# A change to a kernel

A Trainium2 kernel in raw Bass for eight cores. Each change is traced through the code before it is run; then its result is given, and at the end why.

## The inputs

From the reference program:

~~~python
kernel_name = 'mk_seq_postln_d1_jaxref_4096_a33fb0'
def setup_inputs(seed: int = 0):
    np.random.seed(seed)
    _w = jnp.asarray
    def _L0_attn_setup():
        import jax, jax.numpy as jnp
        import numpy as np
        BH = 32
        BW = 32
        key = jax.random.key(seed)
        k1, k2, k3, k4 = jax.random.split(key, 4)
        B, S, K, N = (2, 2048, 4096, 4096)
        data = jax.random.normal(k1, (B, S, K), dtype=jnp.float32)
        weight = jax.random.normal(k2, (N, K), dtype=jnp.float32) * 0.02
        bias = jax.random.normal(k3, (N,), dtype=jnp.float32) * 0.02
        Nb, Kb = (N // BH, K // BW)
        block_on = jax.random.uniform(k4, (Nb, Kb)) < 0.3
        mask = jnp.repeat(jnp.repeat(block_on, BH, axis=0), BW, axis=1).astype(jnp.int32)
        return {'data': data, 'mask': mask, 'weight': weight, 'bias': bias}
    _L0_attn_in = _L0_attn_setup()
    def _L0_ffn_setup():
        import jax, jax.numpy as jnp
        import numpy as np
        E = 8
        R = 16
        TOP_K = 2
        SCALING = 32.0 / 16.0
        D_IN = 4096
        D_OUT = 4096
        key = jax.random.key(seed)
        ks = jax.random.split(key, 6)
        x = jax.random.normal(ks[0], (4, 2048, D_IN), jnp.float32)
        Wb = jax.random.normal(ks[1], (D_OUT, D_IN), jnp.float32) * 0.02
        bias = jax.random.normal(ks[2], (D_OUT,), jnp.float32) * 0.02
        Wr = jax.random.normal(ks[3], (E, D_IN), jnp.float32) * 0.01
        A = jax.random.normal(ks[4], (E, R, D_IN), jnp.float32) * (1.0 / np.sqrt(D_IN))
        Bm = jax.random.normal(ks[5], (E, D_OUT, R), jnp.float32) * 0.01
        return {'x': x, 'Wb': Wb, 'bias': bias, 'Wr': Wr, 'A': A, 'Bm': Bm}
    _L0_ffn_in = _L0_ffn_setup()
    _d = {
        "L0_attn_data": _L0_attn_in["data"],
        "L0_attn_mask": _L0_attn_in["mask"],
        "L0_attn_weight": _L0_attn_in["weight"],
        "L0_attn_bias": _L0_attn_in["bias"],
        "L0_ffn_Wb": _L0_ffn_in["Wb"],
        "L0_ffn_bias": _L0_ffn_in["bias"],
        "L0_ffn_Wr": _L0_ffn_in["Wr"],
        "L0_ffn_A": _L0_ffn_in["A"],
        "L0_ffn_Bm": _L0_ffn_in["Bm"],
    }
    _x0 = _d["L0_attn_data"]
    _d["L0_attn_data"] = jax.random.normal(jax.random.fold_in(jax.random.key(seed), 1), (4, 4096, 4096), dtype=_x0.dtype)
    del _x0
    return _d
~~~

## The kernel

This version passes the check below. Parts that the changes do not touch are left out, as marked.

~~~python
import contextlib
import numpy as np
import ml_dtypes
import concourse.bass as bass
import concourse.mybir as mybir
from concourse.bass_utils import run_bass_kernel_spmd
F32 = mybir.dt.float32
BF16 = mybir.dt.bfloat16
I32 = mybir.dt.int32
AX = mybir.AxisListType.X
ALU = mybir.AluOpType
AF = mybir.ActivationFunctionType
BF = ml_dtypes.bfloat16
D = 4096
KT = D // 128
T = 2048
TW = 512
# ... lines 18 to 26 left out
NST = 4
NXR = 4
NSQ = 2
NO = 4
GRP = 4
DIR = 4
GROUPS_OF = {1: 12, 2: 10}
HALF = KT // 2
def make_steps():
    u = [(0, n, tc, 0) for tc in range(4) for n in range(GRP)]
    u += [(0, n, tc, 0) for n in range(GRP, KT - GRP) for tc in range(4)]
    u += [(0, n, tc, 0) for tc in (0, 1) for n in range(KT - GRP, KT)]
    u += [(0, n, tc, 0) for n in range(KT - GRP, KT) for tc in (2, 3)]
    for ph, c in ((1, 0), (2, 2)):
        u += [(ph, n, c, 0) for n in range(GRP)]
        u += [(ph, n, c + 1, 0) for n in range(GRP)]
        end = GRP + 2 * GROUPS_OF[ph]
        for n in range(GRP, end, 2):
            u += [(ph, n, c, 1), (ph, n, c, 2)]
            if n > GRP:
# ... lines 47 to 54 left out
STEPS = make_steps()
NSTEPS = len(STEPS)
STEP_NO = {u: i + 1 for i, u in enumerate(STEPS)}
HEAD = NTC * GRP
L1_UNITS = 128
def choose_banks():
    banks = []
    for i, (ph, n, tc, k) in enumerate(STEPS):
        if i < HEAD:
            banks.append(i % NB + NB * (i // GRP % 2))
        elif ph == 0 or (k == 0 and n < GRP and ph == 1):
            banks.append(i % NB)
        elif k == 0 and n < GRP:
            banks.append((1, 2, 0)[(n + GRP * (tc % 2)) % 3])
        elif k == 0:
            m = 2 * (n - GRP - 2 * GROUPS_OF[ph]) + tc % 2
            banks.append((0, 2, 0, 3, 1, 2, 0, 3)[m])
        elif k in (1, 4, 6, 7):
            banks.append((n - GRP) // 2 % 2)
# ... lines 74 to 77 left out
WHOLE, PART, REST = 0, 1, 2
def make_events():
    ev = []
    for i, (ph, n, tc, k) in enumerate(STEPS):
        b = BANK[i]
        ev += {0: [(i, WHOLE, ph, n, tc, b, 0)],
               1: [(i, PART, ph, n, tc, b, 0)],
               2: [(i, REST, ph, n, tc, b, 0)],
               3: [(i, REST, ph, n, tc + 1, b, 1)],
               4: [(i, WHOLE, ph, n + 1, tc, b, 0)],
               5: [],
               6: [(i, PART, ph, n, tc + 1, b, 1)],
               7: [(i, PART, ph, n + 1, tc + 1, b, 0),
                   (i, REST, ph, n + 1, tc + 1, 3, 0)]}[k]
    return ev
EVENTS = make_events()
NEV = len(EVENTS)
FREE = []
for _i in range(NSTEPS):
    FREE.append(max([0] + [_e + 1 for _e, _v in enumerate(EVENTS)
                           if _v[0] < _i and _v[5] == BANK[_i]]))
OUTS = [(_v[2], _v[3], _v[4], _e + 1) for _e, _v in enumerate(EVENTS)
        if _v[1] != PART]
NOUT = len(OUTS)
NO_OF = {_o[:3]: _i + 1 for _i, _o in enumerate(OUTS)}
OUT_OF_EVENT = {_o[3]: _i for _i, _o in enumerate(OUTS)}
def group_end(ph):
    return GRP + 2 * GROUPS_OF[ph] - 2
def group_no(ph, n):
    return (n - GRP) // 2 + (GROUPS_OF[1] if ph == 2 else 0)
NSPILL = NO_OF[(2, group_end(2) + 1, 2)]
TURN0 = NO_OF[(2, 0, 2)] - 1
TURN_IN = {}
for _o in range(TURN0, NOUT):
    _s = EVENTS[OUTS[_o][3] - 1][0]
    _late = 2 if STEPS[_s][3] or OUTS[_o][1] == 0 else 1
# ... lines 114 to 124 stand in the diff
CLEAR_AT[12] = GRP
CLEAR_AT.update({108: KT - 4, 110: KT - 3, 112: KT - 2, 114: KT - 1})
NORM_AT = {}
for _p in range(16):
    NORM_AT.setdefault((118, 118, 118, 119, 119, 120, 120, 121, 121, 122, 122,
                        123, 123, 124, 124, 124)[_p], []).append((0, _p))
for _p in range(7):
    NORM_AT.setdefault((126, 126, 126, 127, 127, 128, 128)[_p], []
# ... lines 133 to 148 stand in the diff
NSTG = 4
BACK = 4
def tile_no(ph, n):
    return ph * KT + n
FIFTH = GRP
EXTRA = 3 * KT - DIR - 1
QT = 4
QW = KT // QT
SLOT, PREV, LOADS = {}, {}, {}
for _i in range(3 * KT):
    if _i in (FIFTH, EXTRA):
        SLOT[_i] = NW + (_i == FIFTH)
    elif _i >= 3 * KT - DIR:
        SLOT[_i] = _i - (3 * KT - DIR)
    else:
        SLOT[_i] = (_i - (_i > FIFTH)) % NW
    _same = [_j for _j in range(_i) if SLOT[_j] == SLOT[_i]]
    PREV[_i] = _same[-1] if _same else None
    LOADS[_i] = len([_j for _j in _same if _j > FIFTH]) + 1
# ... lines 168 to 170 left out
for _i, (_ph, _n, _tc, _k) in enumerate(STEPS):
    LAST_OF_TILE[tile_no(_ph, _n + (_k in (4, 5, 7)))] = _i + 1
def build_program():
    nc = bass.Bass("TRN2", target_bir_lowering=False,
                   dynamic_dma_scratch_size=8192)
    def dram_in(name, shape, dt=F32):
        return nc.dram_tensor(name, shape, dt, kind="ExternalInput").ap()
# ... lines 178 to 185 left out
    am = dram_in("am", [128, KT * ER])
    out = nc.dram_tensor("out", [2, KT, 128, TW], F32,
                         kind="ExternalOutput").ap()
# ... lines 189 to 196 stand in the diff
    selm = np.zeros((128, E), dtype=np.float32)
    for j in range(4):
        selm[32 * j:32 * j + E] = np.eye(E, dtype=np.float32)
    selc = nc.inline_tensor(selm, name="selc").ap()
    with contextlib.ExitStack() as st:
        sem = lambda name: st.enter_context(nc.semaphore(name))
# ... lines 203 to 214 left out
        astg = [ovA[:, i * 1024:(i + 1) * 1024].bitcast(F32) for i in range(NO)]
# ... lines 216 to 220 left out
        fstg = [ovB[:, 2048 + i * TW:2048 + (i + 1) * TW] for i in range(NSTG)]
# ... lines 222 to 224 left out
        S1 = sbuf("S1", [128, T], F32)
        S2 = sbuf("S2", [128, T], F32)
# ... lines 227 to 229 left out
        rstd = ln[:, 2 * TW:3 * TW]
        nmr = ln[:, 3 * TW:4 * TW]
# ... lines 232 to 261 left out
        half = lambda S, j: S[:, j * TW:(j + 1) * TW]
        part = {1: [ovB[:, 2048 + i * 1024:2048 + (i + 1) * 1024].bitcast(F32)
                    for i in range(2)],
                2: [half(ln, 0), half(ln, 1)]}
        tstg = [ln[:, i * 256:(i + 1) * 256].bitcast(BF16) for i in range(4)]
        tstg += [lgT[:, i * 256:(i + 1) * 256].bitcast(BF16) for i in range(2)]
# ... lines 268 to 274 stand in the diff
        pstA = psum("pstA")
        pstB = psum("pstB")
        banks = pm + [ph_, plog, pstA, pstB]
# ... lines 278 to 280 left out
        def wblk(i, kt):
            if i == EXTRA:
# ... lines 283 to 287 left out
        def xsum(ph, k, kt, tiles=1):
# ... lines 289 to 291 left out
        sums4 = [S[:, j * TW:(j + 1) * TW] for S in (S1, S2) for j in (0, 1)]
        def fstage(g):
# ... lines 294 to 297 left out
            if r < 8:
                return astg[r - 4]
# ... lines 300 to 303 left out
        s_x = [[sem(f"s_x{tc}_{p}") for p in range(8)] for tc in range(2)]
        s_x += [[sem(f"s_x{tc}_{p}") for p in range(4)] for tc in (2, 3)]
        x_sem = lambda tc, p: s_x[tc][p if tc < 2 else p // 2]
        x_full = lambda tc: 16 if tc < 2 else 32
        s_r = [[sem(f"s_r{tc}_{p}") for p in range(8)] for tc in range(2)]
        s_w = [sem(f"s_w{i}") for i in range(NW + 1)]
        s_wq = [[sem(f"s_wq{i}_{k}") for k in range(QT)]
                for i in range(FIFTH + 1)]
        s_mask = [sem(f"s_mask{i}") for i in range(2)]
# ... lines 313 to 319 stand in the diff
        s_zero = sem("s_zero")
        s_mred = sem("s_mred")
        s_wm = sem("s_wm")
        s_unit = sem("s_unit")
# ... lines 324 to 331 left out
        s_rstd = sem("s_rstd")
        s_x1 = sem("s_x1")
# ... lines 334 to 343 left out
        s_fin = sem("s_fin")
        s_turn = sem("s_turn")
        s_tc = sem("s_tc")
        s_tst = [sem(f"s_tst{i}") for i in range(7)]
# ... lines 348 to 353 stand in the diff
        s_fv = sem("s_fv")
        s_nmt = sem("s_nmt")
# ... lines 356 to 364 left out
        def yblock(b, q_):
            return ytok(2 + b // 4, 4 * q_, 4).rearrange(
# ... lines 367 to 375 left out
        def _(g):
# ... lines 377 to 381 left out
                    g.dma_start(mstg[h], mask[n, :, h * 2048:(h + 1) * 2048]
                                ).then_inc(s_mask[h], 16)
# ... lines 384 to 391 stand in the diff
                    g.dma_start(lorax[:, :], wb[n, :, KT * 128:WT * 128]
                                ).then_inc(s_w[NW], 16)
                    return
                if PREV[i] is not None:
                    g.wait_ge(s_unit, LAST_OF_TILE[PREV[i]])
# ... lines 397 to 402 left out
            def load_parts(n):
                dst = wfifth if n == FIFTH else wt[SLOT[n]]
                for k in range(QT):
                    c = slice(k * QW * 128, (k + 1) * QW * 128)
                    g.dma_start(dst[:, c], w0[n, :, c]).then_inc(s_wq[n][k], 16)
# ... lines 408 to 429 left out
            for n in range(GRP + 1, KT):
# ... lines 431 to 436 left out
            def sums(no):
                ph, n, tc, ev = OUTS[no - 1]
                sl = slice(tc * TW, (tc + 1) * TW)
                g.wait_ge(s_evict, ev)
                g.wait_ge(s_s1, no - 1)
                g.tensor_tensor(S1[:, sl], S1[:, sl],
                                stg[(no - 1) % NST][:, :], ALU.add
                                ).then_inc(s_s1, 1)
                g.wait_ge(s_sq, no)
                g.wait_ge(s_s2, no - 1)
                g.tensor_tensor(S2[:, sl], S2[:, sl],
                                sq[(no - 1) % NSQ][:, :], ALU.add
                                ).then_inc(s_s2, 1)
# ... lines 450 to 456 stand in the diff
            slots_free[EXTRA] = STEP_NO[(2, group_end(2), 2, 5)]
            order = sorted(slots_free, key=slots_free.get)
            again = False
            for no in POOL_SUMS:
                step_no = EVENTS[OUTS[no - 1][3] - 1][0] + 1
                while order and slots_free[order[0]] <= step_no - (no < 137):
                    load_w(1 + (order[0] - KT) // KT, order[0] % KT)
                    order.pop(0)
                if step_no > STEP_NO[(1, group_end(1), 0, 7)] and not again:
                    load_at_again()
                    again = True
                sums(no)
# ... lines 469 to 475 left out
        def _(sy):
            sy.wait_ge(s_wm, masked(1))
            sy.dma_start(bat[:, :], ba).then_inc(s_const, 16)
            sy.dma_start(bft[:, :], bf_).then_inc(s_const, 16)
            sy.dma_start(ident[:, :], identc).then_inc(s_const, 16)
            sy.dma_start(onesf[:, :], onesc).then_inc(s_const, 16)
            sy.dma_start(sel[:, :], selc).then_inc(s_const, 16)
            def reload(tc):
                sy.wait_ge(s_evict, OUTS[NO_OF[(0, KT - 1, tc)] - 1][3])
                for p in range(8):
                    for kt in range(4 * p, 4 * p + 4):
                        i = NO_OF[(0, kt, tc)] - 1
                        sy.wait_ge(s_spill[i % NST], 16 * (i // NST + 1))
                    sy.dma_start(
                        xpiece(tc, p).rearrange("p (k t) -> p k t", t=TW),
                        rdr[tc, 4 * p:4 * p + 4, :, :].transpose([1, 0, 2])
                    ).then_inc(s_r[tc % 2][p], 16)
            for i in range(L1_UNITS):
                _ph, n, tc, _k = STEPS[i]
                if i >= NXR:
                    sy.wait_ge(s_evict, i - NXR + 1)
                if i % GRP == 0 and i < NTC * GRP:
                    for p in range(8):
                        sy.wait_ge(x_sem(tc, p), x_full(tc))
                o = tc * KT * TW
                for b in range(4):
                    sy.dma_start(
# ... lines 503 to 506 left out
                for c in range(2):
                    if i + 1 - NXR == NO_OF[(0, KT - 1, c)]:
                        reload(c)
            def spilled(ph, n, tc):
# ... lines 511 to 518 stand in the diff
                elif q < NSTG:
# ... lines 520 to 552 stand in the diff
                    if k >= NSTG:
                        sy.wait_ge(s_fin, k - NSTG + 1)
                    else:
                        sy.wait_ge(s_g, 4)
                    sy.dma_start(fstg[k % NSTG], udr[k // KT, k % KT, :, :]
                                 ).then_inc(s_urel[k % NSTG], 16)
# ... lines 559 to 566 stand in the diff
                sy.wait_ge(s_tst[r], 16 * len(
                    [j for j in range(NSPILL - TURN0) if turn_slot(j) == r]))
            for n in range(0, end, BACK):
                for tc in (2, 3):
                    tiles = BACK + (tc == 2 and n + BACK == end)
# ... lines 572 to 579 stand in the diff
                sy.dma_start(outt[b, :, q_ * TW:(q_ + 1) * TW], fstage(g)
                             ).then_inc(s_ot[g % NOT_], 16)
            for r in range(NOT_):
                sy.wait_ge(s_ot[r], 16 * len(range(r, GROUPS, NOT_)))
        @block.tensor
        def _(t):
            def stats(k, tc):
                last = NO_OF[(0 if k < 4 else 1, KT - 1, tc)]
                t.wait_ge(s_s1, last)
                t.wait_ge(s_s2, last)
                if k == 0:
                    t.wait_ge(s_const, 16 * 5)
# ... lines 592 to 598 stand in the diff
                         start=True, stop=True).then_inc(s_st, 1)
            def low_rank(tc):
                t.wait_ge(s_at, 16 if tc < 2 else 32)
                if tc == 0:
                    t.wait_ge(s_wr, 16)
# ... lines 604 to 613 stand in the diff
                mm.then_inc(s_h, 1)
                for kt in range(KT):
                    j = kt % 4
# ... lines 617 to 638 left out
            def lora(i):
                ph, n, tc, _k = STEPS[i]
                t.matmul(banks[BANK[i]][:, :], wblk(tile_no(ph, n), KT),
                         g_t[:, tc * TW:(tc + 1) * TW],
                         start=False, stop=True).then_inc(s_unit, 1)
            def token_sums():
                t.wait_ge(s_s1, NOUT)
                t.wait_ge(s_s2, NOUT)
                for b in range(BLOCKS):
                    o = 2 * TW + b * 128
                    t.matmul(pstA[:, b:b + 1], S1[:, o:o + 128], onesf[:, 0:1],
                             start=True, stop=True)
                    mm = t.matmul(pstA[:, 8 + b:9 + b], S2[:, o:o + 128],
                                  onesf[:, 0:1], start=True, stop=True)
                mm.then_inc(s_st, 1)
            for tc in range(NTC):
# ... lines 655 to 658 left out
                for tiles, pieces in steps:
                    for p in pieces:
                        if 0 in tiles:
                            t.wait_ge(x_sem(tc, p), x_full(tc))
                        for n in tiles:
                            i = tc * GRP + n
# ... lines 665 to 674 left out
                            if p == 7:
                                mm.then_inc(s_unit, 1)
# ... lines 677 to 688 left out
            def product(i):
                ph, n, tc, k = STEPS[i]
# ... lines 691 to 699 left out
                summed = {5: 4, 6: 8, 7: 12, 4: 16}.get(k)
                if (ph, n, k) == (2, GRP, 5):
                    t.wait_ge(s_tc, 5)
                if summed and n == GRP:
                    t.wait_ge(s_t, 16 * (ph - 1) + summed)
                t.wait_ge(s_evict, FREE[i])
                for kt in range(HALF):
# ... lines 707 to 713 left out
                         7: xsum(ph, 3, kt)}[k]
                    mm = t.matmul(bank[:, :], w, x,
                                  start=(kt == 0 and k in (1, 2, 5)),
# ... lines 717 to 723 stand in the diff
                if k in (2, 3, 4, 5):
                    w = {2: wblk(a, KT), 3: dl[group_no(ph, n) % 2][:, :],
# ... lines 726 to 730 left out
                mm.then_inc(s_unit, 1)
            routed = None
            for i, (ph, n, tc, k) in enumerate(STEPS):
# ... lines 734 to 743 left out
                elif ph:
                    j = tile_no(ph, n)
                    t.wait_ge(s_w[SLOT[j]],
                              (32 if j == EXTRA else 16) * LOADS[j])
                t.wait_ge(s_evict, FREE[i])
                bank = banks[BANK[i]]
                for kt in range(KT):
# ... lines 751 to 755 left out
                    if routed and i == routed[1] and kt == 16:
                        by_token(routed[0])
# ... lines 758 to 764 stand in the diff
                    mm.then_inc(s_unit, 1)
                elif n == 1:
# ... lines 767 to 773 left out
            for b in range(BLOCKS):
                tc, o = 2 + b // 4, (b % 4) * 128
                t.wait_ge(s_evict, max(e + 1 for e, v in enumerate(EVENTS)
# ... lines 777 to 790 left out
                t.matmul(acc(b)[:, :], g_t[:, tc * TW + o:tc * TW + o + 128],
                         wtok[:, :, KT * 128:WT * 128],
                         start=False, stop=True).then_inc(s_unit, 1)
        @block.vector
        def _(v):
            vn = [0]
            def step(inst):
                inst.then_inc(s_v, 1)
                vn[0] += 1
                v.wait_ge(s_v, vn[0])
            def sum_mask(n):
# ... lines 802 to 808 left out
                step(v.tensor_scalar(q[n % 2][:, :], bs[:, :], 0.0, None,
                                     ALU.is_gt))
            def clear_weights(n):
                tile = wfifth if n == FIFTH else wt[SLOT[n]]
                parts = QT if n <= FIFTH else 1
                for k in range(parts):
# ... lines 815 to 821 left out
                    for b in range(4):
                        wsl = w[:, :, b * 32:(b + 1) * 32]
                        mm = v.tensor_scalar(wsl, wsl, q[n % 2][:, b:b + 1],
                                             None, ALU.mult)
# ... lines 826 to 831 left out
            def evict(e):
                i, kind, ph, n, tc, b, p = EVENTS[e]
                bank = banks[b][:, :]
                v.wait_ge(s_unit, i + 1)
# ... lines 836 to 839 left out
                if kind == PART:
                    v.wait_ge(s_evict, e)
                    if ph == 2 and n <= GRP + 1:
# ... lines 843 to 849 left out
                dst = stg[o % NST][:, :]
# ... lines 851 to 858 left out
                if kind == REST:
                    v.tensor_tensor(dst, bank, part[ph][p], ALU.add
                                    ).then_inc(s_evict, 1)
                else:
                    v.scalar_tensor_tensor(dst, bank, bias, res, ALU.add,
# ... lines 864 to 869 left out
                if n == 0:
                    v.tensor_copy(S1[:, sl], dst).then_inc(s_s1, 1)
                else:
                    v.tensor_tensor(S1[:, sl], S1[:, sl], dst,
# ... lines 874 to 876 left out
                if n == 0:
                    v.tensor_copy(S2[:, sl], sqr).then_inc(s_s2, 1)
                else:
                    v.tensor_tensor(S2[:, sl], S2[:, sl], sqr,
                                    ALU.add).then_inc(s_s2, 1)
# ... lines 882 to 893 stand in the diff
                        3: (at_(c + 1, hi), at_(c + 1, lo)),
                        4: (at_(c, hi), xsum(ph, 2, lo, 4))}[k]
                if k in (2, 4):
                    v.wait_ge(s_t, 16 * (ph - 1) + j - 3)
                v.tensor_tensor(xsum(ph, k, lo, 4), a, b, ALU.subtract
                                ).then_inc(s_t, 1)
            def quarter(i, h):
                return wt[SLOT[i]][:, h * HALF * 128:(h + 1) * HALF * 128]
            def sum_w(ph, n, m):
                a = tile_no(ph, n)
                g = 5 * group_no(ph, n)
                if m == 1:
                    v.wait_ge(s_w[SLOT[a + 1]], 16 * LOADS[a + 1])
                    v.tensor_tensor(wsum, quarter(a + 1, 0), quarter(a + 1, 1),
                                    ALU.add).then_inc(s_ws, 1)
                    return
                v.wait_ge(s_ws, g + m - 1)
                if m == 2:
                    v.wait_ge(s_w[SLOT[a]], 16 * LOADS[a])
                    v.tensor_tensor(quarter(a + 1, 0), quarter(a, 0),
                                    quarter(a + 1, 0), ALU.subtract
                                    ).then_inc(s_ws, 1)
                elif m == 3:
                    v.tensor_tensor(quarter(a, 0), wsum, quarter(a, 0),
                                    ALU.subtract).then_inc(s_ws, 1)
                elif m == 4:
                    v.tensor_tensor(quarter(a, 1), quarter(a, 1), quarter(a, 0),
                                    ALU.subtract).then_inc(s_ws, 1)
                else:
                    v.tensor_tensor(dl[group_no(ph, n) % 2][:, :],
                                    wblk(a, KT), wblk(a + 1, KT),
                                    ALU.subtract).then_inc(s_ws, 1)
            def variance(k):
                v.wait_ge(s_msq, k + 1)
                step(v.scalar_tensor_tensor(rstd[:, :], pstB[:, :], 1.0 / D,
                                            nmr[:, :], ALU.mult,
                                            ALU.subtract))
                v.tensor_scalar(rstd[:, :], rstd[:, :], 0.0, EPS,
                                ALU.max, ALU.add).then_inc(s_var, 1)
            def scaled_mean(k):
                v.wait_ge(s_rstd, k + 1)
# ... lines 935 to 949 stand in the diff
                    ts, xs,
                    pstB[:, :].unsqueeze(1).broadcast_to([128, 2, TW]),
                    ALU.mult))
                v.tensor_tensor(
                    xs, ts, pstA[:, :].unsqueeze(1).broadcast_to([128, 2, TW]),
                    ALU.subtract).then_inc(s_x1, 1)
                v.wait_ge(s_x1, tc * 16 + p + 1)
# ... lines 957 to 961 left out
            def route(tc):
# ... lines 963 to 968 left out
                step(v.reduce_max(m1[:, :].unsqueeze(2), lg, axis=AX))
# ... lines 970 to 972 left out
                step(v.tensor_scalar(lm[:, :], dlt[:, :], 0.0, -1e30,
                                     ALU.is_ge, ALU.mult))
                step(v.tensor_tensor(lm[:, :], lm[:, :], dlt[:, :], ALU.add))
                step(v.reduce_max(m2[:, :].unsqueeze(2), lm3, axis=AX))
                step(v.tensor_tensor(
# ... lines 978 to 980 left out
                step(v.tensor_tensor(wv[:, :], exr[:, :], msk[:, :], ALU.mult))
                step(v.reduce_sum(smr[:, :].unsqueeze(2), wv3, axis=AX))
                step(v.reciprocal(rsr[:, :], smr[:, :]))
                step(v.scalar_tensor_tensor(
                    wn[:, :].rearrange("p (b e) -> p b e", e=E), wv3, 2.0,
                    wide(rsr), ALU.mult, ALU.mult))
# ... lines 987 to 992 left out
            def weigh(tc):
                v.wait_ge(s_wx, tc + 1)
                v.wait_ge(s_h, tc + 1)
# ... lines 996 to 1011 stand in the diff
                if b == 0:
                    v.wait_ge(s_bl, 16)
                v.scalar_tensor_tensor(yb[b % 2], acc(b)[:, :], 1.0, biasl,
                                       ALU.mult, ALU.add,
                                       accum_out=rs[:, b:b + 1]
                                       ).then_inc(s_evict, 1)
                v.wait_ge(s_evict, no)
            def block_moments(b):
                c = slice(b, b + 1)
                step(v.tensor_scalar(nmt[:, c], rs[:, c], -1.0 / D, tsum[:, c],
                                     ALU.mult, ALU.add))
                step(v.scalar_tensor_tensor(ex[:, c], nmt[:, c], nmt[:, c],
                                            tsum[:, 8 + b:9 + b], ALU.mult,
# ... lines 1025 to 1028 left out
            def finish(g):
                b = g // 8
                v.wait_ge(s_rstd, 7 + b)
                if g >= NOT_:
                    v.wait_ge(s_ot[g % NOT_], 16 * (g // NOT_))
                dst, src = fstage(g), yb[b % 2]
                if g % 8 < TURNS:
                    dst = dst.rearrange("p (n c) -> p n c", c=128)
                    src = yblock(b, g % 8)
                v.tensor_scalar(dst, src, nmt[:, b:b + 1],
# ... lines 1039 to 1056 stand in the diff
                k = STEPS[i][3]
                g = (STEPS[i][1] - GRP) // 2
                if i == 0:
                    for j in range(GRP):
# ... lines 1061 to 1064 left out
                if ph == 1 and n == 0 and tc == 0:
                    normalise(1, 7)
                    copy_logits(0)
                    normalise(1, 8)
                    route(0)
                    normalise(1, 9)
# ... lines 1071 to 1083 stand in the diff
                if ph == 0:
                    if no in SUM_AT:
                        sum_mask(SUM_AT[no])
                    if no in CLEAR_AT:
# ... lines 1088 to 1093 stand in the diff
                        summed[ph] += 1
# ... lines 1095 to 1118 stand in the diff
            v.tensor_scalar(tsum[:, 8:16], pstA[:, 8:16], 1.0 / D, EPS,
                            ALU.mult, ALU.add).then_inc(s_ts, 1)
            v.wait_ge(s_ts, 2)
            v.wait_ge(s_tc, NOUT - TURN0)
            v.wait_ge(s_vt, 16 * 2 * ((group_end(2) + 2) // BACK))
            for b in range(BLOCKS):
                block_evict(b)
                block_moments(b)
                for q_ in range(1, 8, 2):
                    finish(8 * b + q_)
        @block.scalar
        def _(sc):
            from concourse.hw_specs import get_activation_tables
            for idx, (nm, funcs) in enumerate(
                    get_activation_tables(nc.m.arch).items()):
                if nm == "natural_log_exp_and_others":
                    sc.add_instruction(mybir.InstLoadActFuncSet(
# ... lines 1136 to 1138 left out
            def deviation(k):
                sc.wait_ge(s_st, k + 1)
                sc.activation(nmr[:, :], pstA[:, :], AF.Square, scale=1.0 / D
                              ).then_inc(s_msq, 1)
                sc.wait_ge(s_var, k + 1)
                sc.activation(nmr[:, :], rstd[:, :], AF.Ln).then_inc(s_ln, 1)
                sc.wait_ge(s_ln, k + 1)
                sc.activation(pstB[:, :], nmr[:, :], AF.Exp, scale=-0.5)
                sc.activation(rstd[:, :], nmr[:, :], AF.Exp, scale=-0.5
                              ).then_inc(s_rstd, 1)
            def block_deviation(b):
                c = slice(b, b + 1)
                sc.wait_ge(s_evict, NEV + 1 + b)
                if b == 0:
                    sc.wait_ge(s_s2, NOUT)
                sc.activation(sq[0][:, :], yb[b % 2], AF.Square,
                              scale=D ** -0.5, accum_out=rq[:, c]
                              ).then_inc(s_bq, 1)
                sc.wait_ge(s_var, 7 + b)
                sc.activation(rt[:, c], vt[:, c], AF.Ln).then_inc(s_ln, 1)
                sc.wait_ge(s_ln, 7 + b)
                sc.activation(rt[:, c], rt[:, c], AF.Exp, scale=-0.5
                              ).then_inc(s_rstd, 1)
                sc.wait_ge(s_rstd, 7 + b)
                sc.activation(mt[:, c], nmt[:, c], AF.Identity,
                              scale=rt[:, c]).then_inc(s_nmt, 1)
            def finish(g):
                b = g // 8
                sc.wait_ge(s_nmt, b + 1)
                if g >= NOT_:
                    sc.wait_ge(s_ot[g % NOT_], 16 * (g // NOT_))
                sc.activation(fstage(g).rearrange("p (n c) -> p n c", c=128),
# ... lines 1171 to 1173 left out
            def exponentials(tc):
                sc.wait_ge(s_dlt, tc + 1)
                sc.activation(exr[:, :], dlt[:, :], AF.Exp).then_inc(s_exp, 1)
                sc.wait_ge(s_wexp, tc + 1)
                if tc:
                    sc.wait_ge(s_g, tc)
                sc.activation(wx, plog[:, :], AF.Copy).then_inc(s_wx, 1)
            def copy_turned(o):
                _ph, n, tc, _ev = OUTS[o]
                j = o - TURN0
                sc.wait_ge(s_turn, j + 1)
                if o >= NSPILL:
                    sc.wait_ge(s_unit, STEP_NO[(2, group_end(2), 2, 4)])
                    sc.activation(ytok(tc, n, 1), turn_bank(j)[:, :], AF.Copy
                                  ).then_inc(s_tc, 1)
                    return
                r = turn_slot(j)
# ... lines 1191 to 1196 stand in the diff
                              ).then_inc(s_tc, 1)
                sc.wait_ge(s_tc, j + 1)
                sc.dma_start(tdr[tc - 2, :, n * TW:(n + 1) * TW], tstg[r]
                             ).then_inc(s_tst[r], 16)
            for i, (ph, n, tc, ev) in enumerate(OUTS):
                no = i + 1
                if ph and n == 0:
                    exponentials(tc)
                if no in DEV_AT:
                    deviation(DEV_AT[no])
                src = stg[i % NST][:, :]
                sc.wait_ge(s_evict, ev)
                if i >= NSQ:
                    sc.wait_ge(s_s2, i - NSQ + 1)
                sc.activation(sq[i % NSQ][:, :], src,
                              AF.Square).then_inc(s_sq, 1)
                if ph < 2:
                    to = (rdr, udr)[ph]
                    sc.dma_start(to[tc, n, :, :], src
# ... lines 1216 to 1219 left out
            sc.wait_ge(s_vt, 16 * 2 * ((group_end(2) + 2) // BACK))
            for b in range(BLOCKS):
                block_deviation(b)
                for q_ in range(0, 8, 2):
                    finish(8 * b + q_)
    return nc
def kernel(L0_attn_data, L0_attn_mask, L0_attn_weight, L0_attn_bias,
# ... lines 1227 to 1229 left out
    x = f32(L0_attn_data).reshape(NCORES, NTC, TW, D)
# ... lines 1231 to 1236 left out
    common = {
# ... lines 1238 to 1242 left out
        "bl": cont(np.broadcast_to(f32(L0_ffn_bias)[D - DIR * 128:],
# ... lines 1244 to 1258 left out
    shards = [np.concatenate(
        [np.asarray(r["out"]).transpose(0, 3, 1, 2).reshape(2 * TW, D),
         np.asarray(r["outt"]).reshape(2 * TW, D)], axis=0)
        for r in res.results]
    full = np.concatenate(shards, axis=0)
    return full.reshape(L0_attn_data.shape[0], L0_attn_data.shape[1], D)
~~~

## The check

Each version is built for the chip and then run in the instruction-level simulator with its race detector on. The run must end, and the outputs must be finite and agree with the reference within bounds. A version can fail by a data race, a semaphore race, a deadlock, NaN or inf, wrong values, a read of memory that it has not written, or a refusal by the build. The simulator fills memory that was never written with NaN and refuses most reads of bytes that still belong to an earlier tile.

## Change 1, to the kernel above

~~~diff
--- before.py
+++ after.py
@@ -114,11 +114,12 @@
     TURN_IN.setdefault(_s + _late, []).append(_o)
 STATS_STEP = {116: (0, 16), 125: (1, 8),
               STEP_NO[(1, GRP, 0, 6)] - 1: (2, 8),
-              STEP_NO[(1, GRP + 10, 0, 6)] - 1: (3, 8),
-              STEP_NO[(2, 1, 2, 0)] - 1: (4, 16),
-              STEP_NO[(2, GRP + 8, 2, 6)] - 1: (5, 8)}
-DEV_AT = {117: 0, 126: 1, NO_OF[(1, GRP + 1, 1)]: 2, NO_OF[(1, GRP + 11, 1)]: 3,
-          NO_OF[(2, 1, 2)]: 4, NO_OF[(2, GRP + 9, 3)]: 5}
+              STEP_NO[(1, GRP + 22, 0, 6)] - 1: (3, 8),
+              STEP_NO[(2, 2, 2, 0)] - 1: (4, 4),
+              STEP_NO[(2, 3, 2, 0)] - 1: (5, 16)}
+DEV_AT = {117: 0, 126: 1, NO_OF[(1, GRP + 1, 1)]: 2, NO_OF[(1, GRP + 23, 1)]: 3,
+          NO_OF[(2, 2, 2)]: 4, NO_OF[(2, 3, 2)]: 5}
+CHUNK_OF = (0, 1, 2, 3, 1, 0)
 SUM_AT = {4 * n - 4: n for n in range(GRP, KT - GRP)}
 SUM_AT.update({107: KT - 4, 109: KT - 3, 111: KT - 2, 113: KT - 1})
 CLEAR_AT = {4 * n - 2: n for n in range(GRP + 1, KT - GRP)}
@@ -133,16 +134,20 @@
                        ).append((1, _p))
 for _p in range(11, 16):
     NORM_AT.setdefault((129, 129, 129, 130, 130)[_p - 11], []).append((1, _p))
+NORM3_AT = {(1, 28, 0): 2, (1, 26, 1): 1, (1, 27, 0): 1, (1, 28, 1): 2,
+            (1, 29, 0): 3, (1, 29, 1): 3, (1, 30, 0): 2, (1, 30, 1): 2}
+NORM2_GROUPS = range(1, 9)
 X_SUMS_AT = {(1, 3, 0): 4, (1, 0, 1): 2, (1, 1, 1): 2, (1, 2, 1): 4,
-             (1, 3, 1): 4, (2, 1, 2): 4, (2, 2, 2): 4, (2, 3, 2): 4,
-             (2, 1, 3): 2, (2, 2, 3): 2}
-FILL = {2: 1, 4: 1, 6: 2}
-NORM_GROUPS = {1: (1, 2, 3, 4, 6, 7, 8, 9), 2: (0, 1, 2, 3, 5, 6, 7, 8)}
-MOMENT_GROUPS = {(1, 0): 2, (1, 5): 3, (2, 4): 5}
+             (1, 3, 1): 4, (2, 1, 2): 4, (2, 2, 2): 2, (2, 3, 2): 2,
+             (2, 0, 3): 2, (2, 1, 3): 2}
+X_SUMS_FIRST = 4
+FINALS = {1: (1,) * 10, 2: (1,) * 10, 3: (1,) * 10, 4: (1,) * 10,
+          6: (2,) * 4 + (1,) * 6, 7: (1,) * 10}
 POOL_SUMS = [i for i in range(117, 137) if i not in (129, 133)]
 POOL_SUMS += [_i + 1 for _i, (_ph, _n, _tc, _e) in enumerate(OUTS)
-              if _i >= 136 and (STEPS[EVENTS[_e - 1][0]][3]
-                                or (_ph == 2 and 0 < _n < GRP))]
+              if (_ph == 1 and (_n >= KT - GRP
+                               or STEPS[EVENTS[_e - 1][0]][3]))
+              or (_ph == 2 and _n and (_n < GRP or STEPS[EVENTS[_e - 1][0]][3]))]
 BLOCKS = 8
 GROUPS = 8 * BLOCKS
 TURNS = 7
@@ -189,8 +194,8 @@
     outt = nc.dram_tensor("outt", [BLOCKS, 128, D], F32, kind="ExternalOutput").ap()
     rdr = nc.dram_tensor("rdr", [NTC, KT, 128, TW], BF16, kind="Internal").ap()
     udr = nc.dram_tensor("udr", [2, KT, 128, TW], BF16, kind="Internal").ap()
+    x1dr = nc.dram_tensor("x1dr", [KT, 128, TW], BF16, kind="Internal").ap()
     tdr = nc.dram_tensor("tdr", [2, 128, KT * TW], BF16, kind="Internal").ap()
-    x1dr = nc.dram_tensor("x1dr", [2, KT, 128, TW], BF16, kind="Internal").ap()
     identc = nc.inline_tensor(np.eye(128, dtype=BF), name="identc").ap()
     onesc = nc.inline_tensor(np.ones((128, 128), dtype=np.float32),
                              name="onesc").ap()
@@ -268,7 +273,9 @@
         tstg.append(sbuf("tx", [128, TW], BF16)[:, :])
         nstg = [ovA[:, 2048:3072], ovA[:, 3072:4096],
                 half(S1, 2).bitcast(BF16), half(S2, 2).bitcast(BF16)]
-        ostg = [astg[2], astg[3], half(S1, 0), half(S2, 0)]
+        ostg = [astg[2], astg[3], half(S1, 0), half(S2, 0), rstd, nmr]
+        NOS = len(ostg)
+        scale1, shift1 = half(S1, 1), half(S2, 1)
         pm = [psum(f"pm{i}") for i in range(NB)]
         ph_ = psum("ph")
         plog = psum("plog")
@@ -313,7 +320,7 @@
         s_xres = [sem(f"s_xres{i}") for i in range(NXR)]
         s_spill = [sem(f"s_spill{i}") for i in range(NST)]
         s_urel = [sem(f"s_urel{i}") for i in range(NST)]
-        s_out = [sem(f"s_out{i}") for i in range(NO)]
+        s_out = [sem(f"s_out{i}") for i in range(6)]
         s_at = sem("s_at")
         s_wr = sem("s_wr")
         s_const = sem("s_const")
@@ -348,6 +355,7 @@
         s_vt = sem("s_vt")
         s_nl = [sem(f"s_nl{i}") for i in range(NSTG)]
         s_nst = [sem(f"s_nst{i}") for i in range(NSTG)]
+        s_keep = sem("s_keep")
         s_ws = sem("s_ws")
         s_t = sem("s_t")
         s_fa = sem("s_fa")
@@ -384,8 +392,8 @@
             def load_w(ph, n):
                 i = tile_no(ph, n)
                 if i == EXTRA:
-                    for j in range(NO):
-                        g.wait_ge(s_out[j], 16 * 64 // NO)
+                    for j in range(NOS):
+                        g.wait_ge(s_out[j], 16 * len(range(j, 64, NOS)))
                     g.wait_ge(s_unit, STEP_NO[(2, group_end(2), 2, 5)])
                     g.dma_start(ovA[:, :], wb[n, :, 0:KT * 128]
                                 ).then_inc(s_w[NW], 16)
@@ -450,7 +458,7 @@
             def load_at_again():
                 g.wait_ge(s_unit, STEP_NO[(1, group_end(1), 0, 5)])
                 for j in (0, 1):
-                    g.wait_ge(s_nst[j], 16 * 8)
+                    g.wait_ge(s_nst[j], 16 * 4)
                 g.dma_start(at, am).then_inc(s_at, 16)
             slots_free = {i: LAST_OF_TILE[PREV[i]] for i in range(KT, 3 * KT - DIR)
                           if i != EXTRA}
@@ -511,8 +519,7 @@
                 i = NO_OF[(ph, n, tc)] - 1
                 sy.wait_ge(s_spill[i % NST], 16 * (i // NST + 1))
             def piece(dram, q):
-                n = 2 * (q % 16)
-                return dram[n:n + 2, :, :].transpose([1, 0, 2])
+                return dram[2 * q:2 * q + 2, :, :].transpose([1, 0, 2])
             def take(q):
                 if q < 2:
                     sy.wait_ge(s_h, 2)
@@ -520,33 +527,41 @@
                     sy.wait_ge(s_st, 3)
                 else:
                     sy.wait_ge(s_nst[q % NSTG], 16 * (q // NSTG))
-                tc = 2 + q // 16
-                for n in (2 * (q % 16), 2 * (q % 16) + 1):
-                    spilled(0, n, tc)
+                for n in (2 * q, 2 * q + 1):
+                    spilled(0, n, 2)
                 sy.dma_start(
                     nstg[q % NSTG].rearrange("p (k t) -> p k t", t=TW),
-                    piece(rdr[tc], q)).then_inc(s_nl[q % NSTG], 16)
+                    piece(rdr[2], q)).then_inc(s_nl[q % NSTG], 16)
             for q in range(NSTG - 1):
                 take(q)
-            for q in range(32):
+            for q in range(16):
                 sy.wait_ge(s_x1, 32 + q + 1)
                 sy.dma_start(
-                    piece(x1dr[q // 16], q),
+                    piece(x1dr, q),
                     nstg[q % NSTG].rearrange("p (k t) -> p k t", t=TW)
                 ).then_inc(s_nst[q % NSTG], 16)
-                if q + NSTG - 1 < 32:
+                if q + NSTG - 1 < 16:
                     take(q + NSTG - 1)
-            for j in range(NSTG):
-                sy.wait_ge(s_nst[j], 16 * 8)
-            for tc in (2, 3):
-                for p in range(8):
-                    k = (1, 2, 3, 4)[2 * (tc - 2) + p // 4]
-                    sy.wait_ge(s_unit, STEP_NO[(1, group_end(1), 0,
-                                                {1: 5, 2: 6, 3: 7, 4: 4}[k])])
+            def last_use(k):
+                sy.wait_ge(s_unit, STEP_NO[(1, group_end(1), 0, k)])
+            def bring_back(tc, pieces, dram):
+                for p in pieces:
                     sy.dma_start(
                         xpiece(tc, p).rearrange("p (k t) -> p k t", t=TW),
-                        x1dr[tc - 2, 4 * p:4 * p + 4, :, :].transpose([1, 0, 2])
+                        dram[4 * p:4 * p + 4, :, :].transpose([1, 0, 2])
                     ).then_inc(s_r[tc % 2][p], 16)
+            for n in range(KT):
+                spilled(0, n, 3)
+            for j in range(NSTG):
+                sy.wait_ge(s_nst[j], 16 * 4)
+            last_use(7)
+            bring_back(3, range(4), rdr[3])
+            last_use(5)
+            bring_back(2, range(4), x1dr)
+            last_use(4)
+            bring_back(3, range(4, 8), rdr[3])
+            last_use(6)
+            bring_back(2, range(4, 8), x1dr)
             for k in range(64 + NSTG):
                 if k < 64:
                     spilled(1, k % KT, k // KT)
@@ -559,8 +574,8 @@
                 if k >= NSTG:
                     j = k - NSTG
                     sy.wait_ge(s_fin, j + 1)
-                    sy.dma_start(out[j // KT, j % KT, :, :], ostg[j % NO]
-                                 ).then_inc(s_out[j % NO], 16)
+                    sy.dma_start(out[j // KT, j % KT, :, :], ostg[j % NOS]
+                                 ).then_inc(s_out[j % NOS], 16)
             end = group_end(2) + 2
             sy.wait_ge(s_unit, STEP_NO[(2, end - 2, 2, 4)])
             for r in range(7):
@@ -572,8 +587,8 @@
                     sy.dma_start(ytok(tc, n, tiles),
                                  tdr[tc - 2, :, n * TW:(n + tiles) * TW]
                                  ).then_inc(s_vt, 16)
-            for s in s_out:
-                sy.wait_ge(s, 16 * 64 // NO)
+            for j in range(NOS):
+                sy.wait_ge(s_out[j], 16 * len(range(j, 64, NOS)))
             for g in range(GROUPS):
                 sy.wait_ge((s_fa, s_fv)[g % 2], g // 2 + 1)
                 b, q_ = g // 8, g % 8
@@ -592,7 +607,7 @@
                 elif k <= 4:
                     t.wait_ge(s_x1, 16 * k)
                 else:
-                    t.wait_ge(s_fin, KT * (k - 4))
+                    t.wait_ge(s_keep, 2)
                 t.matmul(pstA[:, :], onesf[:, :], S1[:, tc * TW:(tc + 1) * TW],
                          start=True, stop=True)
                 t.matmul(pstB[:, :], onesf[:, :], S2[:, tc * TW:(tc + 1) * TW],
@@ -604,10 +619,10 @@
                 else:
                     t.wait_ge(s_g, tc)
                 for kt in range(KT):
-                    if tc < 2 and kt % 2 == 0:
+                    if tc == 2 and kt % 4 == 0:
+                        t.wait_ge(s_r[tc % 2][kt // 4], 32)
+                    if tc != 2 and kt % 2 == 0:
                         t.wait_ge(s_x1, tc * 16 + kt // 2 + 1)
-                    if tc >= 2 and kt % 4 == 0:
-                        t.wait_ge(s_r[tc % 2][kt // 4], 32)
                     mm = t.matmul(ph_[:, :], at[:, kt * ER:(kt + 1) * ER],
                                   xt(tc, kt), start=(kt == 0),
                                   stop=(kt == KT - 1))
@@ -717,7 +732,7 @@
                                   stop=(kt == HALF - 1 and k in (1, 6, 7)),
                                   skip_group_check=True)
                     if i in STATS_STEP and kt == STATS_STEP[i][1]:
-                        stats(STATS_STEP[i][0], STATS_STEP[i][0] % 4)
+                        stats(STATS_STEP[i][0], CHUNK_OF[STATS_STEP[i][0]])
                     if kt == 8:
                         for o in TURN_IN.get(i, ()):
                             turn(o)
@@ -758,7 +773,7 @@
                     if routed and i == routed[1] + 1 and kt == 8:
                         expand(routed[0])
                     if i in STATS_STEP and kt == STATS_STEP[i][1]:
-                        stats(STATS_STEP[i][0], STATS_STEP[i][0] % 4)
+                        stats(STATS_STEP[i][0], CHUNK_OF[STATS_STEP[i][0]])
                     if kt in (10, 20) and kt // 10 <= len(TURN_IN.get(i, ())):
                         turn(TURN_IN[i][kt // 10 - 1])
                 if ph == 0:
@@ -882,12 +897,9 @@
             def sum_x(ph, j):
                 k, h = (1, 2, 3, 4)[j // 4], j % 4
                 c = 0 if ph == 1 else 2
+                if ph == 2 and k != 3:
+                    v.wait_ge(s_r[0][h if k == 1 else 4 + h], 32)
                 at_ = lambda tc, kt: xpiece(tc, kt // 4)
-                if ph == 2:
-                    v.wait_ge(s_r[1][h if k == 1 else 4 + h], 32)
-                    v.wait_ge(s_r[0][h if k == 1 else 4 + h], 32)
-                    if k == 3:
-                        v.wait_ge(s_r[1][h], 32)
                 lo, hi = 4 * h, HALF + 4 * h
                 a, b = {1: (at_(c + 1, lo), at_(c, lo)),
                         2: (at_(c + 1, hi), xsum(ph, 1, lo, 4)),
@@ -935,15 +947,14 @@
                 step(v.scalar_tensor_tensor(pstA[:, :], pstA[:, :], 1.0 / D,
                                             rstd[:, :], ALU.mult, ALU.mult))
             def normalise(tc, p):
-                if tc < 2:
+                if tc == 2:
+                    v.wait_ge(s_nl[p % NSTG], 16 * (p // NSTG + 1))
+                    xs = nstg[p % NSTG]
+                else:
                     if p % 2 == 0:
-                        v.wait_ge(s_r[tc % 2][p // 2], 16)
+                        v.wait_ge(s_r[tc % 2][p // 2], 16 * (tc // 2 + 1))
                     o = (tc * KT + 2 * p) * TW
                     xs = X[:, o:o + 2 * TW]
-                else:
-                    q_ = 16 * (tc - 2) + p
-                    v.wait_ge(s_nl[q_ % NSTG], 16 * (q_ // NSTG + 1))
-                    xs = nstg[q_ % NSTG]
                 xs = xs.rearrange("p (k t) -> p k t", t=TW)
                 ts = tmp[:, :].rearrange("p (k t) -> p k t", t=TW)
                 step(v.tensor_tensor(
@@ -996,16 +1007,26 @@
                 v.tensor_tensor(g_t[:, tc * TW:(tc + 1) * TW], ph_[:, :], wx,
                                 ALU.mult).then_inc(s_g, 1)
             def final(j):
+                if j == KT:
+                    step(v.tensor_scalar(pstB[:, :], scale1, 1.0, None, ALU.mult))
+                    step(v.tensor_scalar(pstA[:, :], shift1, 1.0, None, ALU.mult))
                 v.wait_ge(s_urel[j % NSTG], 16 * (j // NSTG + 1))
                 src = fstg[j % NSTG]
-                dst = ostg[j % NO]
+                dst = ostg[j % NOS]
                 if j == 0:
                     v.wait_ge(s_h, 4)
-                if j >= NO:
-                    v.wait_ge(s_out[j % NO], 16 * (j // NO))
+                if j >= NOS:
+                    v.wait_ge(s_out[j % NOS], 16 * (j // NOS))
                 step(v.tensor_tensor(dst, src, pstB[:, :], ALU.mult))
                 v.tensor_tensor(dst, dst, pstA[:, :],
                                 ALU.subtract).then_inc(s_fin, 1)
+            def keep_stats():
+                v.wait_ge(s_rstd, 5)
+                v.tensor_scalar(scale1, rstd[:, :], 1.0, None, ALU.mult
+                                ).then_inc(s_keep, 1)
+                v.scalar_tensor_tensor(shift1, pstA[:, :], 1.0 / D, rstd[:, :],
+                                       ALU.mult, ALU.mult).then_inc(s_keep, 1)
+                v.wait_ge(s_keep, 2)
             def block_evict(b):
                 no = NEV + 1 + b
                 v.wait_ge(s_unit, NSTEPS + 1 + b)
@@ -1039,18 +1060,17 @@
                                 rt[:, b:b + 1], ALU.add, ALU.mult
                                 ).then_inc(s_fv, 1)
             v.memset(wrt[:, KT * E:KT * E + 24], 0.0).then_inc(s_zero, 1)
-            done = {1: 0, 2: 0}
-            def fill(ph, g, k):
-                if g not in NORM_GROUPS[ph]:
-                    return
-                for _ in range(FILL[k]):
-                    if ph == 1:
-                        normalise(2 + done[1] // 16, done[1] % 16)
-                        done[1] += 1
-                    else:
-                        final(done[2])
-                        final(done[2] + 1)
-                        done[2] += 2
+            finals = [0]
+            normed = {2: 0, 3: 0}
+            def finish_some(ph, g, k):
+                if ph == 2:
+                    for _ in range(FINALS[k][g]):
+                        final(finals[0])
+                        finals[0] += 1
+            def normalise_some(tc, count):
+                for _ in range(count):
+                    normalise(tc, normed[tc])
+                    normed[tc] += 1
             summed = {1: 0, 2: 0}
             for e, (i, kind, ph, n, tc, _b, p) in enumerate(EVENTS):
                 no = e + 1
@@ -1071,13 +1091,20 @@
                     weigh(0)
                     normalise(1, 10)
                 elif ph and n == 0:
+                    if ph == 2 and tc == 2:
+                        for _ in range(X_SUMS_FIRST):
+                            sum_x(2, summed[2])
+                            summed[2] += 1
                     copy_logits(tc)
                     route(tc)
                     weigh(tc)
-                if no in (117, 126) or (ph, n, tc) == (2, 1, 2):
+                if no in (117, 126) or (ph, n, tc) in ((2, 2, 2), (2, 3, 2)):
                     of = DEV_AT[NO_OF[(ph, n, tc)]]
                     variance(of)
-                    scaled_mean(of)
+                    if of == 4:
+                        keep_stats()
+                    else:
+                        scaled_mean(of)
                 if k == 1:
                     sum_w(ph, n, 1)
                 evict(e)
@@ -1088,6 +1115,8 @@
                         clear_weights(CLEAR_AT[no])
                 for q_ in NORM_AT.get(no, ()):
                     normalise(*q_)
+                if (ph, n, tc) in NORM3_AT and kind != PART:
+                    normalise_some(3, NORM3_AT[ph, n, tc])
                 if k == 0 and ph:
                     for _ in range(X_SUMS_AT.get((ph, n, tc), 0)):
                         sum_x(ph, summed[ph])
@@ -1095,24 +1124,20 @@
                 if k == 1:
                     sum_w(ph, n, 2)
                     sum_w(ph, n, 3)
-                if k == 2:
-                    if g == 0:
-                        sum_w(ph, n, 4)
-                        sum_w(ph, n, 5)
-                    fill(ph, g, 2)
-                    if g == 0:
-                        fill(ph, g, 4)
+                if k == 2 and g == 0:
+                    sum_w(ph, n, 4)
+                    sum_w(ph, n, 5)
                 if k == 3 and g + 1 < GROUPS_OF[ph]:
                     sum_w(ph, n + 2, 4)
                     sum_w(ph, n + 2, 5)
-                if k == 4:
-                    fill(ph, g + 1, 4)
-                if k == 6:
-                    if (ph, g) in MOMENT_GROUPS:
-                        variance(MOMENT_GROUPS[ph, g])
-                    fill(ph, g, 6)
-                if k == 7 and kind == REST and (ph, g) in MOMENT_GROUPS:
-                    scaled_mean(MOMENT_GROUPS[ph, g])
+                if k and (kind == REST or k in (1, 4, 6)):
+                    finish_some(ph, g, k)
+                if ph == 1 and k in (2, 6) and g in NORM2_GROUPS:
+                    normalise_some(2, 1)
+                if k == 6 and (ph, g) in ((1, 0), (1, 11)):
+                    variance(2 if g == 0 else 3)
+                if k == 7 and kind == REST and (ph, g) in ((1, 0), (1, 11)):
+                    scaled_mean(2 if g == 0 else 3)
             v.wait_ge(s_st, 7)
             v.tensor_scalar(tsum[:, 0:8], pstA[:, 0:8], -1.0 / D, None, ALU.mult
                             ).then_inc(s_ts, 1)
@@ -1191,6 +1216,8 @@
                 before = len([i for i in range(j) if turn_slot(i) == r])
                 if before:
                     sc.wait_ge(s_tst[r], 16 * before)
+                if j == 0:
+                    sc.wait_ge(s_x1, 64)
                 if j == 7:
                     sc.wait_ge(s_tok, 4)
                 sc.activation(tstg[r], turn_bank(j)[:, :], AF.Copy
~~~

### Trace

1. Hunks in order.
- STATS_STEP, DEV_AT, CHUNK_OF: statistics 3, 4, 5 move to other steps; 4 is chunk 1 and 5 is chunk 0.
- NORM3_AT, NORM2_GROUPS, X_SUMS_AT, FINALS, POOL_SUMS: where the vector engine normalises, sums and finishes, and which sums Pool takes.
- `x1dr` shrinks to one chunk; `ostg` gains `rstd` and `nmr` (six slots); `scale1`, `shift1` lie in S1 and S2, half 1; `s_out` has six; new `s_keep`.
- `load_w` for EXTRA waits on six `s_out`; `load_at_again` waits for 4 stores per slot.
- Sync: `take` covers chunk 2 only; `bring_back` loads raw chunk 3 from `rdr` and chunk 2 from `x1dr`; output stores go modulo NOS.
- Tensor: `stats` waits on `s_keep` for k = 5; `low_rank` waits by chunk.
- Vector: `sum_x`, `normalise`, `final`, `keep_stats` and the event loop.
- Scalar: `copy_turned` waits for `s_x1` 64 at j = 0.

2. Counts. NORM2_GROUPS has 8 groups with k in (2, 6): 16. NORM3_AT sums 2+1+1+2+3+3+2+2 = 16. X_SUMS for phase 2: 4 first, then 4+2+2+2+2 = 16. FINALS: five rows of 10 plus 8+6 = 64. The guard `kind == REST or k in (1, 4, 6)` admits one event per step, step 7 included. All totals match, with no spare final.

3. Bring-back. Do the loads overwrite live sums? Removed mapping {1: 5, 2: 6, 3: 7, 4: 4} put sums 1, 2 in chunk 2 and 3, 4 in chunk 3. The new calls wait `last_use(7)` for chunk 3 low, 5 for chunk 2 low, 4 for chunk 3 high and 6 for chunk 2 high. Same mapping. `normalise(3, p)` waits `s_r[1][p//2]` at 16*(3//2+1) = 32, the second load. Closed.

4. `nstg`: 16 pieces over 4 slots give 4 stores each, matching `16 * 4`. S1 and S2 half 2 hold slots 2 and 3; the vector engine writes S1 half 2 for (2,0,2) only after `sum_x(2, 0)` waited for `s_r[0]` at 32, which Sync issues after all `s_nst` waits. Closed.

5. Temporary region. `tstg[0..3]` lies in the first half of `ln`. If `tmp` shares it (its line is left out), late normalises could meet a turned tile; `sc.wait_ge(s_x1, 64)` at j = 0 covers all 64 normalises.

6. Kept statistics. `stats(4)` waits `s_x1` 64, so readers of pstA and pstB are done. The scalar engine writes `rstd`, `s_rstd` reaches 5, and `keep_stats` copies into S1 and S2 half 1, whose chunk-1 sums were consumed before `s_st`. `stats(5)` waits `s_keep` 2 before overwriting pstA. `keep_stats` runs before the event's `evict`, and `stats(4)` is at kt 4 of that same step, so no cycle arises here. At j = 32, `final` moves both values to PSUM in fp32, which the Trainium skill's PSUM page allows for VectorE. Closed.

7. `ostg[4]`, `ostg[5]` are `rstd` and `nmr`. First `final` runs in group 0 of phase 2, after `scaled_mean(5)` at (2,3,2). `final(4)` overwrites `rstd` after its last reader. Closed.

8. EXTRA on Pool. Lines: `slots_free[EXTRA] = STEP_NO[(2, group_end(2), 2, 5)]`; the loop runs `while order and slots_free[order[0]] <= step_no ...: load_w(...)` before `sums(no)`. EXTRA then waits `s_out[j]` at 16*len(range(j, 64, 6)): 11 for j < 4, 10 for j = 4, 5, that is 64 stores. group_end(2) = 4+20-2 = 22. Which sum triggers it?

9. Order of the last group. Step 7's second event is `(i, REST, ph, n + 1, tc + 1, 3, 0)`: bank 3 plus part 0. Step 5 has no event of its own, and step 5 likely precedes 7. Output (2,23,3) comes from step 7 and is in POOL_SUMS, as its k is nonzero. Hence at the latest before `sums` of (2,23,3), Pool enters `load_w` for EXTRA and waits for all 64 outputs to be stored.

10. Which finals are then missing? `FINALS[3][9] = 1` and `FINALS[4][9] = 1`. The event of step 3, (2,22,3), and of step 4, (2,23,2), each carry one. Step 4 is likely after step 7. Step 3 accumulates (start only for k in 1, 2, 5) while step 7's REST must see the earlier content; in the loop, `k == 3` handles the next group's `sum_w(ph, n + 2, 4)`, so step 3 of a group comes after steps 1 and 2 of the next one. So at least the step-4 final, and evidently both, follow step 7. At most 63 outputs can exist until the vector engine handles (2,23,2).

11. Can the vector engine reach (2,23,2) while Pool is held? The spill read-back uses `tiles = BACK + (tc == 2 and n + BACK == end)` with end = 24: chunk 2 reads tiles 20 to 24, so (2,24,2) was spilled. Only outputs below NSPILL = NO_OF[(2, 23, 2)] are spilled, so (2,24,2) precedes (2,23,2) in the event order. NORM3_AT's listing (28,0), (26,1), (27,0) for phase 1 agrees.

12. (2,24,2) has k = 0 and n = 24, so POOL_SUMS excludes it and the vector engine does its sum: `v.tensor_tensor(S1[:, sl], S1[:, sl], dst, ...)`. `s_s1` is one counter over all outputs, and Pool uses it as `g.wait_ge(s_s1, no - 1)`. The vector engine's own wait lies in left-out lines. Its sum in chunk 2 must follow Pool's earlier chunk-2 sums, and the counter is only meaningful if raised in output order, so a wait for the preceding output is what the printed protocol requires.

13. The cycle. Pool holds the sum of (2,23,3) until 64 stores are done. The last store needs the final after (2,23,2). The vector engine is stopped before that in the sum for (2,24,2), waiting for the earlier sum of (2,23,3). Sync waits on `s_fin` for the missing finals. Does the old order escape? Its phase-2 groups ended at 8, so all finals preceded group 9; the new FINALS removes that.

14. Remaining places. `load_at_again` is triggered past step 7 of phase 1 and waits only for step 5, already past, and for `s_nst`, complete by group 8. Token sums write pstA after `s_s1` NOUT, raised by the vector engine after its last final. Both close.

15. Forecast. Sums, copies and buffer reuse close; the one fault is the cycle of steps 8 to 13. It does not depend on the schedule, because every edge is a program-order or counted wait. Its sole unprinted link is the vector engine's wait on `s_s1`. The run is expected to stop late in phase 2, with Pool waiting on `s_out`.

Verdict before the run: it deadlocks (chance of passing: 9 in 100).

### Result

The version deadlocked.

~~~text
DeadlockException: Deadlock detected!
simulate(): machine quiescent with 5 timeline(s) still parked — deadlock:
  Core 0: DVE waits for PL, PL waits for SP, SP waits for DVE.
  Core 0: DVE is stuck at I-15856 (EventSemaphore, just before kernel.py:888): s_s1 (Sem193) is 237 and must be >= 238. PL I-1115 (TensorTensor, kernel.py:450) would add 1, but comes 9 instructions after I-1106, where PL is stuck; 10 more instructions would add to it.
  Core 0: PL is stuck at I-1106 (EventSemaphore, just after kernel.py:455): s_out2 (Sem181) is 160 and must be >= 176. SP I-2370 (DMACopy, kernel.py:577) would add 16, but comes 1 instruction after I-2369, where SP is stuck.
  Core 0: SP is stuck at I-2369 (EventSemaphore, just before kernel.py:577): s_fin (Sem212) is 62 and must be >= 63. DVE I-15870 (TensorTensor, kernel.py:1021) would add 1, but comes 14 instructions after I-15856, where DVE is stuck; 1 more instruction would add to it.
  Core 0: PE is stuck at I-11357 (EventSemaphore, just before kernel.py:700): s_evict (Sem192) is 305 and must be >= 306. DVE I-15865 (TensorTensor, kernel.py:875) would add 1, but comes 9 instructions after I-15856, where DVE is stuck; 16 more instructions would add to it.
  Core 0: ACT is stuck at I-17323 (EventSemaphore, just before kernel.py:1238): s_evict (Sem192) is 305 and must be >= 306. DVE I-15865 (TensorTensor, kernel.py:875) would add 1, but comes 9 instructions after I-15856, where DVE is stuck; 16 more instructions would add to it.
~~~

## Trying a fix

Steps 8 to 13 found it: DVE needs s_s1 238, PL needs s_out2 176, and SP needs s_fin 63 but has 62. FINALS leaves two finals behind DVE's wait for Pool's sum 238; moving them ahead of it is one cure. Moving them from rows 3 and 4 to row 6 keeps 64.

~~~diff
--- before.py
+++ after.py
@@ -142,6 +142,6 @@
              (2, 0, 3): 2, (2, 1, 3): 2}
 X_SUMS_FIRST = 4
-FINALS = {1: (1,) * 10, 2: (1,) * 10, 3: (1,) * 10, 4: (1,) * 10,
-          6: (2,) * 4 + (1,) * 6, 7: (1,) * 10}
+FINALS = {1: (1,) * 10, 2: (1,) * 10, 3: (1,) * 9 + (0,),
+          4: (1,) * 9 + (0,), 6: (2,) * 6 + (1,) * 4, 7: (1,) * 10}
 POOL_SUMS = [i for i in range(117, 137) if i not in (129, 133)]
 POOL_SUMS += [_i + 1 for _i, (_ph, _n, _tc, _e) in enumerate(OUTS)
~~~

The total stays 30 + 9 + 9 + 16 = 64, and the last final now follows the evict of (2,23,3), before DVE asks for Pool's sum 238. All 64 stores can then complete while Pool waits. The move at j = KT comes slightly earlier, still after both statistics. The remaining risk is a fault in the tail that the stop hid, such as reuse of rstd and nmr in left-out staging lines. Chance of passing: 86 in 100.

The patched version passed the check.

The run confirms that moving two finals ahead of DVE's wait for Pool's sum 238 lets the program end, with outputs within bounds. It is a cure by placement: the 64 finals and every wait stay, and only the last two finals of the spread are given up. Narrowing EXTRA's waits to `s_out[0]` and `s_out[1]`, whose buffers lie in `ovA`, is another place to mend, not run here. The patched version was not run on a chip.

## Why change 1 failed

The rule comes from the code: a wait placed before work on one in-order queue must not need anything behind that work. Before the change, `NORM_GROUPS[2]` ended at group 8, so every final preceded Pool's gate in the last group. A chip would hang as well: the semaphore waits cannot be satisfied.

The trace in hindsight. The forecast was right, by the right cause; steps 8 to 13 decide it. Recounted, 64 finals, waits of 11 and 10 stores, and `group_end(2)` = 22 all hold.

Step 15 is false: "Its sole unprinted link is the vector engine's wait on `s_s1`". The order of steps in `make_steps` is also left out, and steps 9 to 11 infer it. Step 12 rested on the unseen wait.

The failing run shows that wait, and its count of finals bears out "evidently both" in step 10. That output 238 is (2,23,3) and 239 is (2,24,2) is likely; the message names no tile. The patched version passed, so the deadlock hid no second fault that this check finds.

To carry over. When work is spread later in a kernel, check every wait for its full count that sits on another queue ahead of a shared in-order counter. Let none of the counted work depend on what stands behind that wait; waiting only for what the guarded bytes need can cut the counted work down.
